# A change to a kernel

A Trainium2 kernel in raw Bass. Each change is traced through the code before it is run; then its result is given, and at the end why.

## The inputs

The reference program's inputs, by name, type and shape:

~~~text
x: float32 [2, 512, 256]
ctx_1024: float32 [2, 1024, 256]
mask_1x1xSxS2_ik0: int32 [1, 1, 512, 1024]
mask_BxSxS2_bk0: bool [2, 512, 1024]
L0_xattn_Wq: float32 [256, 256]
L0_xattn_bq: float32 [256]
L0_xattn_Wk: float32 [256, 256]
L0_xattn_bk: float32 [256]
L0_xattn_Wv: float32 [256, 256]
L0_xattn_bv: float32 [256]
L0_xattn_Wo: float32 [256, 256]
L0_xattn_bo: float32 [256]
L0_ffn_w_red: float32 [256, 16]
L0_ffn_wg: float32 [8, 16]
L0_ffn_W1: float32 [8, 256, 512]
L0_ffn_b1: float32 [8, 512]
L0_ffn_W2: float32 [8, 512, 256]
L0_ffn_b2: float32 [8, 256]
L1_xattn_Wq: float32 [256, 256]
L1_xattn_Wk: float32 [256, 256]
L1_xattn_Wv: float32 [256, 256]
L1_xattn_gq: float32 [256]
L1_xattn_bq: float32 [256]
L1_xattn_gk: float32 [256]
L1_xattn_bk: float32 [256]
L1_xattn_gv: float32 [256]
L1_xattn_bv: float32 [256]
L1_ffn_sg: float32 [704, 256]
L1_ffn_su: float32 [704, 256]
L1_ffn_sd: float32 [256, 704]
L1_ffn_rg: float32 [7, 704, 256]
L1_ffn_ru: float32 [7, 704, 256]
L1_ffn_rd: float32 [7, 256, 704]
L1_ffn_wr: float32 [7, 256]
L1_ffn_rb: float32 [7]
~~~

## The kernel

This version passes the check below. Parts that the changes do not touch are left out, as marked.

~~~python
from contextlib import ExitStack
import concourse.bass as bass
from concourse import mybir
F32 = mybir.dt.float32
BF16 = mybir.dt.bfloat16
I32 = mybir.dt.int32
U32 = mybir.dt.uint32
U8 = mybir.dt.uint8
ALU = mybir.AluOpType
ACT = mybir.ActivationFunctionType
AX = mybir.AxisListType.X
D = 256
H = 16
# ... lines 14 to 18 left out
NT = NB * S // 128
# ... lines 20 to 27 left out
EPS = 1e-5
# ... lines 29 to 31 left out
R_TOKEN, R_GATE, R_MORE, R_FIRST = D, D + 1, D + 2, D + 3
EXP0 = 2 * F0 + NJ0 * D
NG = 4
# ... lines 35 to 41 stand in the diff
    def up(self):
        self.n += 1
        return self.sem, 1
    def now(self):
        return self.sem, self.n
def build(nc, A, out):
# ... lines 48 to 50 left out
    def sem(name):
        if name not in made:
            made[name] = ctx.enter_context(nc.semaphore(name))
        return made[name]
    def sb(name, shape, dt):
        return ctx.enter_context(nc.sbuf_tensor(name, shape, dt))
    X = sb("X", [128, NT, D], F32)
# ... lines 58 to 83 left out
    W = sb("W", [128, 8 * SLOT], F32)
# ... lines 85 to 89 left out
    RB = [W[:, o:o + 2048].rearrange("p (t c) -> p t c", c=32 * H) for o in (a0 + 7168, a0 + 14336)]
    RW = W[:, a0 + 11264:a0 + 12288].rearrange("p (t c) -> p t c", c=D)
# ... lines 92 to 94 left out
    OB = W[:, a0 + 12288:a0 + 14336].rearrange("p (i q c) -> p i q c", i=2, c=D)
# ... lines 96 to 102 left out
    MIg = W[:, a0 + 8192:a0 + 9216].bitcast(I32)
    MUg = W[:, a0 + 8192:a0 + 8448].bitcast(U8)
    m0i = W[:, 0:4096].bitcast(I32).rearrange("p (q n) -> p q n", q=4)
# ... lines 106 to 113 left out
    BSZ = W[:, 16384:17408]
# ... lines 115 to 123 left out
    MV = sb("MV", [128, 32, 2], F32)
    ST = sb("ST", [128, 32, 6], F32)
    NW = sb("NW", [128, 5, 32], F32)
# ... lines 127 to 150 left out
    posi = sb("posi", [128, 2, NT], I32)
    posm = sb("posm", [128, 4], I32)
    gw = sb("gw", [128, 2, NT], F32)
# ... lines 154 to 189 left out
    NORMS = {True: ordered(["x0_0", "x0_1", "rows0_0", "rows0_1", "keys1", "vals1", "x1_0", "q1_0", "x1_1", "q1_1", "rows1_0",
                            "rows1_1"]),
             False: ordered(["x0_0", "x0_1", "rows0_0", "rows0_1", "x1_0", "x1_1", "rows1_0", "rows1_1"])}
    NORMS["again"] = ordered(["rows0_0", "x1_0", "q1_0"])
    NORM_SEM = {True: "stats", False: "stats", "again": "stats_again"}
    COLUMN = {"x0_0": 0, "x0_1": 4, "rows0_0": 8, "rows0_1": 12, "keys1": 16, "vals1": 20, "x1_0": 24, "q1_0": 28, "x1_1": 0,
              "q1_1": 4, "rows1_0": 8, "rows1_1": 12}
# ... lines 197 to 200 left out
        after = (["close1", "project1", "rows0_1", "x1_0", "q1_0"], ["rows1_1"])
# ... lines 202 to 217 left out
        seven += ["logits1_1", "ranks1"]
        return {6: ordered(six), 7: ordered(seven)}
    USES = bank_uses()
# ... lines 221 to 234 stand in the diff
        m, e = [], []
        for l in range(NB):
            m += [("top", l, 0, i) for i in range(8)] + [("top", l, 1, i) for i in range(4)]
            for n in range(STEPS):
                for gap in range(4):
# ... lines 240 to 242 left out
                    e += BESIDE_E.get((l, n, gap), [])
# ... lines 244 to 247 left out
    def e_bank(use):
        return 3 + (E_USES[use] - 1) % 3
# ... lines 250 to 253 left out
    def e_claim(use):
        if E_USES[use] > 3:
            pe.wait_ge(sem("e_free"), E_USES[use] - 3)
        return e_bank(use)
    def m_full(use):
        return sem("m_full"), M_USES[use]
    def e_full(use):
        return sem("e_full"), E_USES[use]
    def m_freed(use):
        return sem("m_free"), M_USES[use]
    def e_freed(use):
        return sem("e_free"), E_USES[use]
# ... lines 266 to 291 left out
    def turned_heads(bank, rows, g):
        for t in range(4):
            m = pe.transpose(PS[:, bank, t * 128:(t + 1) * 128], rows[:, t, 128 * g:128 * (g + 1)], ident[:, :])
        return m
    def heads(rows):
        return rows.rearrange("p (h v) -> p h v", v=32)[:, :, 0:HD]
    def by_head(row):
        return row.rearrange("p (h d) -> p h d", d=HD)
    def half(bank, j):
        return PS[:, bank, (j % 2) * 256:(j % 2 + 1) * 256]
    def projected(bank, j, wi, src, c):
        for k in range(2):
# ... lines 304 to 309 stand in the diff
    def inverse_root_steps(v, c0, n):
        var = MV[:, c0:c0 + n, 1]
        a, b, y, t = (NW[:, i, c0:c0 + n] for i in range(4))
        dve.tensor_scalar(a, var, EPS, -0.5, ALU.add, ALU.mult).then_inc(*v.up())
        settle(v, dve.tensor_scalar(b, var, EPS, None, ALU.add))
        settle(v, dve.tensor_scalar(y.bitcast(I32), b.bitcast(I32), -0.5, MAGIC, ALU.mult, ALU.add))
        for _ in range(3):
            yield
# ... lines 318 to 320 left out
    def aggregates(v, c0, srcs, come=None):
        n = len(srcs)
        for i in range(n):
            if come:
                dve.wait_ge(*come[i])
            dve.bn_stats(ST[:, c0 + i, :], srcs[i]).then_inc(*v.up())
            yield
        dve.wait_ge(*v.now())
        for i in range(n):
            dve.bn_aggr(MV[:, c0 + i, :], ST[:, c0 + i, :]).then_inc(*v.up())
        dve.wait_ge(*v.now())
    def moments(v, c0, srcs, come=None):
        n = len(srcs)
        yield from aggregates(v, c0, srcs, come)
        yield
        yield from inverse_root_steps(v, c0, n)
        return dve.scalar_tensor_tensor(NW[:, 4, c0:c0 + n], MV[:, c0:c0 + n, 0], -1.0, NW[:, 2, c0:c0 + n], ALU.mult, ALU.mult)
    def statistics(v, name, srcs, fast=True, come=None):
        last = yield from moments(v, COLUMN[name], srcs, come)
        last.then_inc(sem(NORM_SEM[fast]), 1)
        dve.wait_ge(sem(NORM_SEM[fast]), NORMS[fast][name])
    def settle_pool(p, ins):
        ins.then_inc(*p.up())
        pool.wait_ge(*p.now())
    def whole(steps):
        while True:
            try:
                next(steps)
            except StopIteration as end:
                return end.value
    def normal_dve(name, i, dst, src):
        c = COLUMN[name] + i
        return dve.tensor_scalar(dst, src, MV[:, c, 0:1], NW[:, 2, c:c + 1], ALU.subtract, ALU.mult)
    def normal_act(name, i, dst, src):
        c = COLUMN[name] + i
        return act.activation(dst, src, ACT.Identity, bias=NW[:, 4, c:c + 1], scale=NW[:, 2, c:c + 1])
# ... lines 357 to 400 left out
    def key_counts_rest(v, n, c, u):
# ... lines 402 to 404 left out
        yield
        settle(v, dve.tensor_tensor(u, u, c, ALU.mult))
        settle(v, dve.tensor_reduce(fsum[:, 3:4], u, AX, ALU.add))
        yield
        settle(v, dve.tensor_tensor(some, some, fsum[:, 3:4], ALU.add))
        settle(v, dve.tensor_scalar(some, some, 0.0, None, ALU.is_equal))
        yield
# ... lines 412 to 423 left out
    def sp_start():
        sp.dma_start(X[:, 0:4, :], x_v[:, 0:4, :]).then_inc(sem("x0"), 16)
        sp.dma_start(WH[:, 1, :, :], A["L0_xattn_WqH"].rearrange("(k p) n -> p k n", p=128)).then_inc(sem("wh1"), 16)
        sp.dma_start(X[:, 4:8, :], x_v[:, 4:8, :]).then_inc(sem("x1"), 16)
# ... lines 428 to 433 left out
    def pool_start():
# ... lines 435 to 442 left out
                           pattern=[[1, 128]], channel_multiplier=-1).then_inc(c, 1)
        for dst, pattern in ((iota_e, [[1, 16]]), (iota_j, [[128, 8]]), (iota_t, [[1, TILES1]])):
            pool.iota(dst[:, :], pattern=pattern, base=0, channel_multiplier=0,
# ... lines 446 to 454 stand in the diff
            pool.wait_ge(sem("bias_parts"), 2 * s + 1)
            pool.tensor_tensor(bsf, bsf, bsp[:, s, :], ALU.subtract).then_inc(sem("bias_parts"), 1)
            pool.wait_ge(sem("bias_parts"), 2 * s + 2)
            pool.tensor_copy(bsp[:, s + 1, :], bsf).then_inc(sem("bias_parts"), 1)
# ... lines 459 to 465 stand in the diff
        pool.iota(RB[1][:, 0, R_TOKEN:R_TOKEN + 1].bitcast(I32), pattern=[[0, 1]], base=NB * S, channel_multiplier=1
                  ).then_inc(sem("pads"), 1)
    def act_start():
# ... lines 469 to 477 left out
        act.wait_ge(sem("stats"), NORMS[True]["x0_0"])
        for i in (2, 3):
            normal_act("x0_0", i, XN[:, i, :], X[:, i, :]).then_inc(sem("xn"), 1)
# ... lines 481 to 485 left out
        act.wait_ge(sem("stats"), NORMS[True]["x0_1"])
        for i in (2, 3):
            normal_act("x0_1", i, XN[:, 4 + i, :], X[:, 4 + i, :]).then_inc(sem("xn"), 1)
# ... lines 489 to 510 left out
    def queries_turned(l, b, g, bank):
        return act.activation(QT[:, g, 512 * b:512 * b + 512], PS[:, bank, :], ACT.Identity, bias=cb[:, (0, 3)[l], g:g + 1],
                              scale=cols[:, 0, g:g + 1] if l == 0 else cb[:, 2, g:g + 1])
    def queries_out(l, n, bank):
        act.wait_ge(*at(l, "q_ps", n + 1))
        return queries_turned(l, n // 4, n % 4, bank)
    def pe_start():
# ... lines 518 to 523 left out
        pe.wait_ge(sem("consts"), CONSTS)
# ... lines 525 to 549 left out
    def dve_start():
# ... lines 551 to 559 left out
        dve.wait_ge(*v.now())
# ... lines 561 to 563 left out
        for b in range(NB):
            name = f"x0_{b}"
            dve.wait_ge(sem(f"x{b}"), 16)
            whole(statistics(v, name, [X[:, 4 * b + t, :] for t in range(4)]))
            for i in (0, 1):
                normal_dve(name, i, XN[:, 4 * b + i, :], X[:, 4 * b + i, :]).then_inc(sem("xn"), 1)
# ... lines 570 to 579 left out
        whole(key_counts_rest(v, 0, mc[0][:, 0, :], mt[0]))
        dve.wait_ge(sem("consts"), CONSTS)
# ... lines 582 to 586 left out
    def values(j):
# ... lines 588 to 590 left out
        dve.tensor_tensor(by_value(VV[:, j, :]), by_head(half(4 + j // 2, j)), by_head(BC[:, 0, :]), ALU.add
# ... lines 592 to 594 left out
    def dve_wg():
        dve.wait_ge(*m_full("wg"))
        ps = PS[:, m_bank("wg"), :]
# ... lines 598 to 604 stand in the diff
        y, t, a = (wgt[:, i, :] for i in range(3))
        settle_pool(p, pool.tensor_scalar(a, wgs[:, 2, :], 1e-8, None, ALU.max))
        settle_pool(p, pool.tensor_scalar(y.bitcast(I32), a.bitcast(I32), -0.5, MAGIC, ALU.mult, ALU.add))
        for _ in range(4):
            settle_pool(p, pool.tensor_tensor(t, y, y, ALU.mult))
            settle_pool(p, pool.tensor_tensor(t, t, a, ALU.mult))
            settle_pool(p, pool.tensor_scalar(t, t, -0.5, 1.5, ALU.mult, ALU.add))
            settle_pool(p, pool.tensor_tensor(y, y, t, ALU.mult))
# ... lines 613 to 616 left out
        for t in range(NT):
            pool.tensor_tensor(X[:, t, :], X[:, t, :], BC[:, 1, :], ALU.add).then_inc(sem("x_bo"), 1)
    def pe_scores(l, s, i):
        if s == STEPS:
            return
        b, g, use = s // 4, s % 4, ("top", l, s, i)
        r = 32 * (i % 4)
        if i == 0:
            if l == 0:
                pe.wait_ge(*at(0, "masked", min(s, 3) + 1))
            elif s > 3:
                pe.wait_ge(*e_freed(f"q1t1_{g}"))
        bank = m_claim(use)
        for q in range(2):
            c = 512 * b + 128 * (2 * (i // 4) + q)
            m = pe.matmul(PS[:, bank, q * FK:(q + 1) * FK], QT[r:r + 32, g, c:c + 128],
                          KT[r:r + 32, g, b * FK:(b + 1) * FK], start=True, stop=True)
        m.then_inc(sem("m_full"), 1)
    def pe_weights(l, s, k):
        b, g, i, use = s // 4, s % 4, HEADS_W[k], ("weights", l, s, k)
# ... lines 637 to 639 left out
        bank = e_claim(use)
        pe.matmul(PS[:, bank, :], KT[r:r + 32, g, b * FK + kb * 128:b * FK + (kb + 1) * 128],
                  QT[r:r + 32, g, 512 * b:512 * (b + 1)], start=True, stop=True).then_inc(sem("e_full"), 1)
# ... lines 643 to 650 left out
    def pe_outputs(l, s, kb):
# ... lines 652 to 656 left out
        pe.wait_ge(*e_freed(("weights", l, s, 4 * kb + 3)))
# ... lines 658 to 685 left out
    def rows_for(l, b):
        return [OB[:, b, i, :] if l == 0 else OB1[b][:, i, 0:D] for i in range(4)]
# ... lines 688 to 691 left out
    def turn_ring(use, rows):
        turn4(e_claim(use + "_0"), rows, 0).then_inc(sem("e_full"), 1)
# ... lines 694 to 698 left out
    def pe_beside(l, n, gap):
        if l == 0:
# ... lines 701 to 707 left out
            elif n in (1, 2) and gap in (1, 3):
                pe.wait_ge(sem("mu1"), 4 * n)
                bank = m_claim(f"count{n - 1}_{gap // 2}")
# ... lines 711 to 714 left out
            elif (n, gap) == (5, 3):
                pe.wait_ge(sem("wp_3"), 16)
                pe.wait_ge(*e_freed("close0_0"))
# ... lines 718 to 723 left out
            elif (n, gap) == (7, 2):
                pe.wait_ge(*e_freed("rows0_0_0"))
                pe.wait_ge(*m_freed("rows0_0_1"))
# ... lines 727 to 747 stand in the diff
        pe.wait_ge(*at(0, "qt", 4))
        for i in range(8):
            pe_scores(0, 0, i)
            if i % 2:
                queries_second(i // 2)
        pe_scores(0, 1, 0)
        pe_scores(0, 1, 1)
        pe_turn_max(0, 0)
        pe_scores(0, 1, 2)
        pe_scores(0, 1, 3)
        pe.wait_ge(*at(0, "qt", 8))
# ... lines 759 to 765 stand in the diff
                pe_scores(l, s, i)
            return
        for k in range(2):
# ... lines 769 to 776 stand in the diff
        pe_beside(l, n, 0)
        pe_pairs(l, n, 1)
        pe_outputs(l, n - 1, 1)
# ... lines 780 to 792 left out
        use = ("top", l, s, i)
# ... lines 794 to 801 left out
    def dve_divide(l, s, v):
# ... lines 803 to 806 left out
        dst = OB[:, b, :, 64 * g:64 * (g + 1)].rearrange("p q (j d) -> p q j d", d=HD)
        freed(7, dve.tensor_tensor(dst, o[:, :, :, 0:HD], bb(rlf[:, :, :], HD), ALU.mult))
    def add_projected(use, b):
        for j in range(2):
            dve.wait_ge(*full(6 + j, use))
            xj = X[:, 4 * b + 2 * j:4 * b + 2 * j + 2, :]
# ... lines 813 to 815 left out
    def add_outputs(v, b):
        x = X[:, 4 * b:4 * b + 4, :]
        dve.wait_ge(sem("free7"), USES[7][("turned", 1, 4 * b + 3)])
        settle(v, dve.tensor_tensor(x, x, OB[:, b, :, :], ALU.add))
    def rows_of(b):
        return [X[:, 4 * b + t, :] for t in range(4)]
    def combine(v, b):
        for t in range(4 * b, 4 * b + 4):
            dve.wait_ge(*got(t))
            dve.scalar_tensor_tensor(X[:, t, :], OB[:, b, t % 4, :], gw[:, 0, t:t + 1], X[:, t, :], ALU.mult, ALU.add
                                     ).then_inc(*v.up())
# ... lines 827 to 834 stand in the diff
            beside(i)
        dve_top(l, 1, 0)
        dve_top(l, 1, 1)
# ... lines 838 to 840 left out
    def dve_beside(l, n, gap):
        if l == 0:
# ... lines 843 to 848 left out
            elif (n, gap) == (5, 3):
                for j in range(2):
                    use, xj = f"project0_{j}", X[:, 2 * j:2 * j + 2, :]
                    dve.wait_ge(*m_full(use))
                    dve.tensor_tensor(xj, xj, PS[:, m_bank(use), :].rearrange("p (t c) -> p t c", c=D), ALU.add
                                      ).then_inc(sem("m_free"), 1)
# ... lines 855 to 879 stand in the diff
        use = f"count{b}_{hf}"
        dve.wait_ge(*m_full(use))
        ps = PS[:, m_bank(use), :]
# ... lines 883 to 887 left out
    def counts_rest(v, b):
# ... lines 889 to 891 left out
        yield
        yield from key_counts_rest(v, 1 + b, masked1[:, b, :], mt[1])
    def full_free(bank, use):
        return sem(f"free{bank}"), USES[bank][use]
    def act_weights(l, s, k):
        use = ("weights", l, s, k)
        act.wait_ge(*e_full(use))
        if s >= 2 and k == 0:
            act.wait_ge(*full(6, ("outputs", l, s - 2)))
        act.activation(PX[s % 2][:, HEADS_W[k], :], PS[:, e_bank(use), :], ACT.Exp).then_inc(sem("e_free"), 1)
# ... lines 902 to 908 left out
    def act_xt_ring(use, b):
        act.wait_ge(*e_full(use + "_0"))
        act.activation(XT[:, 0, 512 * b:512 * b + 512], PS[:, e_bank(use + "_0"), :], ACT.Copy).then_inc(sem("e_free"), 1)
# ... lines 912 to 917 left out
    def act_rows(l, b, fast=True):
        name = f"rows{l}_{b}"
        act.wait_ge(sem("stats"), NORMS[fast][name])
        for i in range(4):
            normal_act(name, i, rows_for(l, b)[i], X[:, 4 * b + i, :]).then_inc(sem("rows"), 1)
    def act_x1(b, fast=True):
        name = f"x1_{b}"
        act.wait_ge(sem("stats"), NORMS[fast][name])
        for i in range(4):
            normal_act(name, i, OB[:, b, i, :], X[:, 4 * b + i, :]).then_inc(sem("x1_rows"), 1)
# ... lines 928 to 933 left out
    def dve_rows(l, b):
        name = f"rows{l}_{b}"
# ... lines 936 to 945 stand in the diff
                q = 4 + 2 * n + gap // 2
                mask_cast(q, q + 1)
            elif (n, gap) == (5, 1):
                act_xt_ring("close0", 0)
# ... lines 950 to 975 stand in the diff
        for gap in range(4):
            act_weights(l, n, 2 * gap)
# ... lines 978 to 1050 left out
    def dve_general(l, v):
# ... lines 1052 to 1059 left out
        def normal_rows(gamma):
            whole(moments(v, 0, [half(2 + j // 2, j) for j in range(4)])).then_inc(*v.up())
            dve.wait_ge(*v.now())
# ... lines 1063 to 1075 left out
        for b in range(NB):
# ... lines 1077 to 1099 left out
            for c in range(2):
                turn()
                if l == 1:
                    normal_rows(True)
                    dve.wait_ge(*v.now())
# ... lines 1105 to 1117 left out
            for qb in range(4):
                for h in range(H):
                    turn()
                    dve.tensor_tensor(SMg, pair(0).rearrange("p a n -> p (a n)"), MBg[:, qb, :], ALU.add).then_inc(*v.up())
                    dve.wait_ge(*v.now())
# ... lines 1123 to 1151 left out
        dve.wait_ge(*v.now())
# ... lines 1153 to 1226 left out
    def gates_act(u):
        l, t0, nt, n, bank = ROUTINGS[u]
        act.wait_ge(sem("lg"), u + 1)
        if l == 0:
            act.activation(R1[:, t0:t0 + nt, :], LG[:, t0:t0 + nt, :], ACT.Exp).then_inc(sem("ex"), 1)
        else:
            act.activation(rs[:, 4, :], rs[:, 3, :], ACT.Exp).then_inc(sem("ex"), 1)
    def gates0(v, u):
        l, t0, nt, n, bank = ROUTINGS[u]
        dve.wait_ge(sem("ex"), u + 1)
        settle(v, dve.tensor_reduce(rs[:, 5, t0:t0 + nt], R1[:, t0:t0 + nt, :], AX, ALU.add))
        settle(v, dve.reciprocal(gw[:, 0, t0:t0 + nt], rs[:, 5, t0:t0 + nt]))
        yield
    def gates1(v):
# ... lines 1241 to 1244 left out
        for b in range(NB):
            ts = slice(4 * b, 4 * b + 4)
            dve.tensor_copy(OB1[b][:, :, R_GATE], gw[:, 1, ts]).then_inc(sem("gates1"), 1)
            dve.tensor_tensor(OB1[b][:, :, R_MORE], gw[:, 0, ts], gw[:, 1, ts], ALU.subtract).then_inc(sem("gates1"), 1)
# ... lines 1249 to 1304 left out
    def tables1(v):
# ... lines 1306 to 1316 left out
        dve.wait_ge(*v.now())
        dve.tensor_copy(tei[:, :], tef[:, :]).then_inc(sem("tiles"), 1)
        yield
    def scatter(u):
# ... lines 1321 to 1323 left out
        elif l:
            pool.wait_ge(sem("wz"), 16)
# ... lines 1326 to 1351 left out
        def up(i):
            pe.wait_ge(sem("xs_ready"), i + 1)
            if i < E0:
                pe.wait_ge(*at(0, f"w_{i}", 32))
            if i > 1:
                pe.wait_ge(sem("gelu"), NJ0 * (i - 1))
            for j in range(NJ0):
                if j == NJ0 // 2:
                    half(i, "up")
                for k in range(2):
                    o = expert(i) + k * F0 + j * 128
                    m = pe.matmul(PS[:, up_bank(i), j * 128:(j + 1) * 128], W[:, o:o + 128], XS0[:, i % 2, k, :],
                                  start=(k == 0), stop=(k == 1))
            m.then_inc(sem("up"), 1)
# ... lines 1366 to 1396 left out
            act.wait_ge(sem("up"), i + 1)
# ... lines 1398 to 1411 left out
                dve.wait_ge(sem("up"), i - 1)
# ... lines 1413 to 1421 left out
    def got(t):
        return sem(f"got_{t}"), 16
# ... lines 1424 to 1527 left out
        gate, up, rest = UPS_BANKS[r % 2]
# ... lines 1529 to 1551 left out
        gate, up, rest = UPS_BANKS[r % 2]
# ... lines 1553 to 1561 left out
        gate, up, rest = UPS_BANKS[r % 2]
# ... lines 1563 to 1578 left out
    def start_fast_dve():
# ... lines 1580 to 1587 left out
        for s in range(4):
            late = counts_rest(v, s - 2) if s > 1 else iter(())
            dve_step(0, s, v, late)
            whole(late)
    def fork(e, i, v=None):
# ... lines 1593 to 1595 left out
        second = (second_pe, lambda: second_dve(Steps(v.sem, v.n)), second_act, lambda: second_pool(TILES0), second_sp)[i]
# ... lines 1597 to 1606 left out
    def fast_pe():
# ... lines 1608 to 1627 left out
        def mid(i):
# ... lines 1629 to 1637 left out
            elif i == 15:
# ... lines 1639 to 1641 left out
                turned_heads(5, RB[0], 3).then_inc(sem("q_ps"), 1)
# ... lines 1643 to 1656 left out
        def beside(i):
# ... lines 1658 to 1662 left out
            elif 7 <= i < 11:
# ... lines 1664 to 1668 left out
                turned_heads(5, RB[0], i - 7).then_inc(sem("k_ps"), 1)
# ... lines 1670 to 1672 left out
            elif i == 14:
                taken(6, "q1_0")
                taken(7, "q1_0")
                turned_heads(5, RB[0], 0).then_inc(sem("q_ps"), 1)
# ... lines 1677 to 1692 left out
    def again_pe():
        ffn0_pe(OVER, nothing)
        pe.wait_ge(sem("again_rows"), 8)
        for k in range(2):
            turn4(6 + k, [OB[:, 0, j, :] for j in range(4)], k).then_inc(sem("again_turned"), 1)
# ... lines 1698 to 1702 left out
        for g in range(NG):
            turned_heads((5, 2, 0, 1)[g], RB[0], g).then_inc(sem("again_turned"), 1)
# ... lines 1705 to 1745 left out
    def fast_dve():
        v = Steps(sem("dve_fast"))
        empty = iter(())
# ... lines 1749 to 1751 left out
        def rows_early():
            dve.wait_ge(*m_freed("project0_1"))
            yield from statistics(v, "rows0_0", rows_of(0))
            yield from dve_rows(0, 0)
        dve.wait_ge(sem("x_bo"), NT)
        for s in range(4, 8):
            late = rows_early() if s == 6 else empty
            dve_step(0, s, v, late)
            whole(late)
        dve.wait_ge(sem("logits_ps"), 1)
        settle(v, logits_dve(0, 0, 4, 2))
        whole(choose_experts(v, 0))
        dve.wait_ge(sem("ranks"), 1)
        whole(places0(v, 0, (sem("ranked"), 1)))
# ... lines 1766 to 1769 left out
        whole(gates0(v, 0))
        def beside(i):
            if i == 0:
                add_projected("project1", 1)
                whole(statistics(v, "rows0_1", rows_of(1)))
            elif i == 2:
                dve_xt("rows0_1", 1)
            elif i == 3:
                dve.wait_ge(sem("logits_ps"), 2)
                settle(v, logits_dve(0, 4, 4, 5))
                whole(choose_experts(v, 1))
# ... lines 1781 to 1788 stand in the diff
            elif i == 6:
                dve.wait_ge(sem("nv_raw"), 2)
                whole(statistics(v, "vals1", [NV[:, j, :] for j in range(4)]))
            elif i == 8:
# ... lines 1793 to 1796 left out
                for j in range(4):
                    dve.tensor_tensor(by_value(VV[:, j, :]), by_head(NV[:, j, :]), by_head(BC[:, 1, :]), ALU.add
# ... lines 1799 to 1805 left out
            elif i == 11:
                dve.wait_ge(sem("kept"), 16)
                whole(combine(v, 0))
                whole(statistics(v, "x1_0", rows_of(0)))
                for j in range(2):
                    normal_dve("x1_0", j, OB[:, 0, j, :], X[:, j, :]).then_inc(sem("x1_rows"), 1)
            elif i == 12:
                dve_xt("x1_0", 0)
            elif i == 13:
                raw = [half(6 + j // 2, j) for j in range(4)]
                whole(statistics(v, "q1_0", raw, True, [full(6 + j // 2, "q1_0") for j in range(4)]))
                dve.wait_ge(sem("pads"), 3)
                normal_dve("q1_0", 2, heads(RB[0][:, 2, :]), by_head(half(7, 2))).then_inc(*v.up())
                freed(7, normal_dve("q1_0", 3, heads(RB[0][:, 3, :]), by_head(half(7, 3))))
# ... lines 1820 to 1826 left out
    def again_dve(v):
        dve.wait_ge(sem("restored"), 16)
        whole(statistics(v, "rows0_0", rows_of(0), "again"))
        ffn0_dve(OVER, nothing)
        for t in range(4):
            dve.wait_ge(sem("again_got"), 64)
            dve.scalar_tensor_tensor(X[:, t, :], OB[:, 0, t, :], gw[:, 0, t:t + 1], X[:, t, :], ALU.mult, ALU.add).then_inc(*v.up())
        dve.wait_ge(*v.now())
        whole(statistics(v, "x1_0", rows_of(0), "again"))
# ... lines 1836 to 1838 left out
        whole(statistics(v, "q1_0", [half(6 + j // 2, j) for j in range(4)], "again"))
        dve.wait_ge(sem("again_xt"), 2 + NG)
        turns = 2 + NG
        for n in range(12):
# ... lines 1843 to 1849 left out
            dve.wait_ge(sem("again_turned"), turns)
            q, c = 2 * (i // 4), 32 * (i % 4) + ROW_MAX
            dve.tensor_reduce(NM[:, g, q:q + 2, c], PS[:, 0, :].rearrange("p (q n) -> p q n", q=2), AX, ALU.max
# ... lines 1853 to 1873 stand in the diff
        def beside1(n):
            if n == 0:
                dve_divide(1, 6, v)
                dve_divide(1, 7, v)
                add_outputs(v, 1)
                whole(statistics(v, "rows1_1", rows_of(1)))
# ... lines 1880 to 1884 left out
            elif n == 4:
# ... lines 1886 to 1888 left out
                whole(choose_experts(v, 2))
            elif n == 5:
                gates1(v)
                dve.wait_ge(*full(7, "ranks1"))
                whole(places1(v, full_free(7, "ranks1")))
                whole(tables1(v))
        shared_dve(beside1)
    def fast_act():
# ... lines 1897 to 1899 left out
        gates_act(0)
# ... lines 1901 to 1904 left out
        act_xt("close1", (6, 7), 1)
        def beside(i):
            if i == 1:
# ... lines 1908 to 1915 stand in the diff
                for j in range(4):
                    normal_act("keys1", j, heads(RB[0][:, j, :]), by_head(KW[:, j, :])).then_inc(sem("nk_rows"), 1)
            elif i == 6:
                act.wait_ge(sem("stats"), NORMS[True]["vals1"])
                for j in range(4):
                    normal_act("vals1", j, NV[:, j, :], NV[:, j, :]).then_inc(sem("nv_rows"), 1)
            elif i == 11:
                act.wait_ge(sem("stats"), NORMS[True]["x1_0"])
                for j in (2, 3):
                    normal_act("x1_0", j, OB[:, 0, j, :], X[:, j, :]).then_inc(sem("x1_rows"), 1)
            elif i == 12:
                act_xt("x1_0", (6,), 0)
            elif i == 13:
                act.wait_ge(sem("stats"), NORMS[True]["q1_0"])
                act.wait_ge(sem("pads"), 3)
                normal_act("q1_0", 0, heads(RB[0][:, 0, :]), by_head(half(6, 0))).then_inc(sem("q1_half"), 1)
                freed(6, normal_act("q1_0", 1, heads(RB[0][:, 1, :]), by_head(half(6, 1))))
            elif i == 14:
                queries_out(1, 0, 5).then_inc(sem("qt"), 1)
                act.wait_ge(*full(6, "q1t0_1"))
                freed(6, queries_turned(1, 0, 1, 6))
            elif i == 15:
                act.wait_ge(*full(7, "q1t0_2"))
# ... lines 1939 to 1944 stand in the diff
        fork(act, 2)
    def again_act():
        act.wait_ge(sem("stats_again"), 1)
        for i in range(4):
            normal_act("rows0_0", i, OB[:, 0, i, :], X[:, i, :]).then_inc(sem("again_rows"), 1)
        ffn0_act(OVER, nothing)
        act.wait_ge(sem("stats_again"), 2)
        for i in range(4):
            normal_act("x1_0", i, OB[:, 0, i, :], X[:, i, :]).then_inc(sem("again_rows"), 1)
# ... lines 1954 to 1956 left out
        for j in range(4):
            normal_act("q1_0", j, heads(RB[0][:, j, :]), by_head(half(6 + j // 2, j))).then_inc(sem("again_rows"), 1)
        for g in range(NG):
            act.wait_ge(sem("again_turned"), 3 + g)
            queries_turned(1, 0, g, (5, 2, 0, 1)[g]).then_inc(sem("again_xt"), 1)
    def second_act():
# ... lines 1963 to 1966 left out
        def beside1(n):
# ... lines 1968 to 1971 left out
            elif n == 4:
                gates_act(2)
        shared_act(beside1)
    def fast_pool():
# ... lines 1976 to 1978 left out
        pool.memset(RB[0], 0.0).then_inc(sem("pads"), 1)
# ... lines 1980 to 1982 left out
        for t in range(4):
            gather0(t, posm[:, t:t + 1], E0).then_inc(got(t)[0], 16)
# ... lines 1985 to 1991 left out
        for t in range(4):
            gather0(t, posi[:, 0, t:t + 1], 4 * TILES0).then_inc(sem("again_got"), 16)
    def second_pool(ntile):
# ... lines 1995 to 2000 stand in the diff
    def experts_sp(ntile):
        for e in range(E0):
            load0(e)
        pad = RB[1][:, 0, 0:D]
# ... lines 2005 to 2007 left out
        sp.dma_start(out[NB * S:, :], pad).then_inc(sem("begun"), 16)
        sp.dma_start(xs1.rearrange("(t p) c -> p t c", p=128),
                     RB[1][:, 0, 0:ROW1].unsqueeze(1).to_broadcast([128, TILES1, ROW1])).then_inc(sem("wz"), 16)
    def fast_sp():
# ... lines 2012 to 2020 left out
        sp.dma_start(xk, X[:, 0:4, :]).then_inc(sem("kept"), 16)
        ffn0_sp(MAIN, {0: (sem("scattered"), SCATTERED[0]), E0: (sem("scattered"), SCATTERED[1])})
        fork(sp, 4)
    def again_sp():
        sp.wait_ge(sem("stats"), NORMS[True]["q1_0"])
        sp.dma_start(X[:, 0:4, :], xk).then_inc(sem("restored"), 16)
        sp.dma_start(xs[TILES0 * 128:, :].rearrange("(t p) c -> p t c", p=128),
                     RB[1][:, 0, 0:D].unsqueeze(1).to_broadcast([128, 3 * TILES0, D])).then_inc(sem("refilled"), 16)
        ffn0_sp(OVER, {TILES0: (sem("again_scattered"), 128)})
    def second_sp():
        for t in range(4, 8):
            sp.wait_ge(*got(t))
# ... lines 2033 to 2035 left out
    def general_pe():
# ... lines 2037 to 2048 left out
        for b in range(NB):
            pe.wait_ge(sem("x1_rows"), 4 * b + 4)
            for k in range(2):
                turn4(6 + k, [OB[:, b, j, :] for j in range(4)], k).then_inc(sem("turned"), 1)
# ... lines 2053 to 2064 left out
    def general_dve():
        v = Steps(sem("dve_general"))
        dve.wait_ge(*m_full(("top", 0, 5, 3)))
        dve.wait_ge(*e_full(("weights", 0, 3, 7)))
        dve.wait_ge(*e_freed(("weights", 0, 3, 7)))
# ... lines 2070 to 2079 left out
        def routing(u):
            whole(choose_experts(v, u))
            dve.wait_ge(sem("ranks"), u + 1)
            if u == 2:
                whole(places1(v, (sem("ranked"), 3)))
                whole(tables1(v))
            else:
                whole(places0(v, u, (sem("ranked"), u + 1)))
# ... lines 2088 to 2126 left out
    def general_pool():
# ... lines 2128 to 2131 left out
        for t in range(NT):
            gather0(t, posi[:, 0, t:t + 1], 4 * TILES0).then_inc(got(t)[0], 16)
        pool.wait_ge(sem("stats"), NORMS[False]["rows1_0"])
# ... lines 2135 to 2137 left out
    def general_sp():
# ... lines 2139 to 2142 left out
        for t in range(NT):
            sp.wait_ge(*got(t))
# ... lines 2145 to 2162 left out
    def tiles1(n):
# ... lines 2164 to 2183 left out
        def act_way():
# ... lines 2185 to 2191 left out
            act.dma_start(o_v[:, 0:4, :], X[:, 0:4, :]).then_inc(sem("begun"), 16)
# ... lines 2193 to 2197 left out
            act.dma_start(o_v[:, 4:8, :], X[:, 4:8, :]).then_inc(sem("begun"), 16)
# ... lines 2199 to 2202 left out
        def dve_way():
            v = Steps(sem("dve_routed"))
# ... lines 2205 to 2209 left out
            def take_slots(r):
# ... lines 2211 to 2214 left out
                dve.tensor_copy(slots[:, r, 0:1].bitcast(I32), row[:, R_TOKEN:R_TOKEN + 1].bitcast(I32)).then_inc(sem("slots"), 1)
# ... lines 2216 to 2226 left out
        def pool_way():
            pool.wait_ge(sem("begun"), 48)
# ... lines 2229 to 2264 left out
    sp.wait_ge(sem("begun"), 48)
# ... lines 2266 to 2282 left out
def laid_out(i, np):
# ... lines 2284 to 2303 left out
    whole = F1 // 128 * 128
# ... lines 2305 to 2324 left out
~~~

## The check

Each version is built for the chip and then run in the instruction-level simulator with its race detector on. The run must end, and the outputs must be finite and agree with the reference within bounds. A version can fail by a data race, a semaphore race, a deadlock, NaN or inf, wrong values, a read of memory that it has not written, or a refusal by the build. The simulator fills memory that was never written with NaN and refuses most reads of bytes that still belong to an earlier tile.

## Change 1, to the kernel above

~~~diff
--- before.py
+++ after.py
@@ -35,7 +35,7 @@
 ROW_MAX, ROW_MASK = HD, HD + 1
 COLS = 11
 MAGIC = float(0x5F3759DF)
-CONSTS = 11
+CONSTS = 12
 class Steps:
     def __init__(self, sem, n=0):
         self.sem, self.n = sem, n
@@ -221,14 +221,15 @@
     HEADS_W = (2, 3, 0, 1, 6, 7, 4, 5)
     BESIDE_M = {(0, 0, 1): ["wg"], (0, 1, 1): ["count0_0"], (0, 1, 3): ["count0_1"], (0, 2, 1): ["count1_0"],
                 (0, 2, 3): ["count1_1"], (0, 5, 1): ["close0_1"], (0, 5, 3): ["project0_0", "project0_1"],
-                (0, 7, 1): ["rows0_0_1"], (1, 1, 1): ["x1_1_1"]}
-    BESIDE_E = {(0, 5, 1): ["close0_0"], (0, 7, 1): ["rows0_0_0"], (1, 1, 1): ["x1_1_0"], (1, 1, 3): ["q1_1_0", "q1_1_1"],
-                (1, 3, 0): ["q1t1_0"], (1, 3, 1): ["q1t1_1"], (1, 3, 3): ["q1t1_2"], (1, 4, 3): ["q1t1_3"]}
+                (0, 7, 1): ["rows0_0_1"], (1, 1, 3): ["x1_1_1"]}
+    BESIDE_E = {(0, 5, 1): ["close0_0"], (0, 7, 1): ["rows0_0_0"], (1, 1, 3): ["x1_1_0"], (1, 2, 0): ["q1_1_0", "q1_1_1"],
+                (1, 3, 1): ["q1t1_0"], (1, 3, 3): ["q1t1_1"], (1, 4, 1): ["q1t1_2"], (1, 5, 1): ["q1t1_3"]}
+    LATE_HEADS = ((3, 1), (3, 3), (4, 1), (5, 1))
     def tops_of(l, n, gap):
-        if (l, n, gap) in ((1, 2, 2), (1, 2, 3), (1, 3, 0)):
+        if (l, n, gap) in ((1, 2, 2), (1, 2, 3), (1, 3, 0), (1, 3, 1)):
             return []
-        if (l, n) == (1, 3):
-            return [(4, i) for i in range(4 * gap - 4, 4 * gap)] if gap < 3 else [(5, i) for i in range(4)]
+        if (l, n, gap) in ((1, 3, 2), (1, 3, 3), (1, 4, 0), (1, 4, 1)):
+            return [(n + 1, 4 * (gap % 2) + i) for i in range(4)]
         s, first = (n + 1, 4 + 2 * gap) if gap < 2 else (n + 2, 2 * gap - 4)
         return [(s, i) for i in (first, first + 1) if s < STEPS]
     def ring_uses():
@@ -304,6 +305,7 @@
             m = pe.matmul(half(bank, j), src[:, k, c:c + 128], WP[:, wi, k, :], start=(k == 0), stop=(k == 1))
         return m
     own = Steps(sem("dve_own"))
+    pool_own = Steps(sem("pool_early"))
     def settle(v, ins):
         ins.then_inc(*v.up())
         dve.wait_ge(*v.now())
@@ -446,9 +448,9 @@
                       allow_small_or_imprecise_dtypes=True).then_inc(c, 1)
         pool.memset(one8[:, :], 1.0).then_inc(c, 1)
         pool.memset(NM[:, :, :, :], 0.0).then_inc(c, 1)
+        pool.memset(BSZ, 0.0).then_inc(c, 1)
         pool.wait_ge(c, CONSTS - 1)
         pool.memset(iota_j[:, 0:1], -1.0).then_inc(c, 1)
-        pool.memset(BSZ, 0.0).then_inc(sem("bs_zero"), 1)
         pool.wait_ge(sem("small"), 16)
         pool.tensor_copy(bsp[:, 0, :], bsf).then_inc(sem("bias_parts"), 1)
         for s in range(2):
@@ -459,7 +461,7 @@
         pool.wait_ge(sem("bias_parts"), 5)
         pool.dma_start(bd.rearrange("s e n -> e s n"), bsp).then_inc(sem("bd"), 16)
         pool.wait_ge(sem("bd"), 16)
-        pool.wait_ge(sem("bs_zero"), 1)
+        pool.wait_ge(c, CONSTS)
         pool.dma_start(BS[0:3, :], bd.rearrange("s e n -> s (e n)")).then_inc(sem("bs"), 16)
         pool.memset(RB[1], 0.0).then_inc(sem("pads"), 1)
         pool.wait_ge(sem("pads"), 1)
@@ -598,7 +600,7 @@
         dve.tensor_copy(b1c[:, :], ps[:, 24:56]).then_inc(sem("b1"), 1)
         dve.tensor_copy(wgs[:, :, :].rearrange("p a e -> p (a e)"), ps[:, 0:24]).then_inc(sem("m_free"), 1)
     def early_pool():
-        p = Steps(sem("pool_early"))
+        p = pool_own
         pool.wait_ge(sem("small2"), 80)
         pool.tensor_tensor(wgq[:, :], wgT[:, :], wgT[:, :], ALU.mult).then_inc(sem("wg_sq"), 1)
         pool.wait_ge(*m_freed("wg"))
@@ -727,21 +729,19 @@
                 pe.wait_ge(sem("wgc"), 2)
                 logits_pe(0, 0, 4, 2).then_inc(sem("logits_ps"), 1)
         else:
-            if (n, gap) == (1, 1):
+            if (n, gap) == (1, 3):
                 pe.wait_ge(sem("x1_rows"), 8)
                 turn_ring("x1_1", rows_for(0, 1))
-            elif (n, gap) == (1, 3):
+            elif (n, gap) == (2, 0):
                 pe.wait_ge(*e_freed("x1_1_0"))
                 pe.wait_ge(*m_freed("x1_1_1"))
                 for j in range(2):
                     project_half(e_claim(f"q1_1_{j}"), j, 2, 1).then_inc(sem("e_full"), 1)
-            elif (n, gap) == (3, 0):
-                pe.wait_ge(sem("q1_rows"), 4)
-                turned_heads(e_claim("q1t1_0"), RB[1], 0).then_inc(sem("e_full"), 1)
-            elif (n, gap) == (3, 1):
-                turned_heads(e_claim("q1t1_1"), RB[1], 1).then_inc(sem("e_full"), 1)
-            elif n in (3, 4) and gap == 3:
-                turned_heads(e_claim(f"q1t1_{n - 1}"), RB[1], n - 1).then_inc(sem("e_full"), 1)
+            elif (n, gap) in LATE_HEADS:
+                g = LATE_HEADS.index((n, gap))
+                if g == 0:
+                    pe.wait_ge(sem("q1_rows"), 4)
+                turned_heads(e_claim(f"q1t1_{g}"), RB[1], g).then_inc(sem("e_full"), 1)
             elif (n, gap) == (7, 1):
                 turn_rows(1, 0)
     def pe_first():
@@ -759,7 +759,7 @@
         pe.wait_ge(sem("vals"), 4)
     def pe_pairs(l, n, gap):
         tops = tops_of(l, n, gap)
-        if gap % 2:
+        if gap % 2 or len(tops) > 2:
             pe_weights(l, n, 2 * gap)
             pe_weights(l, n, 2 * gap + 1)
             for s, i in tops:
@@ -769,8 +769,6 @@
             for s, i in tops[k:k + 1]:
                 pe_scores(l, s, i)
             pe_weights(l, n, 2 * gap + k)
-        for s, i in tops[2:]:
-            pe_scores(l, s, i)
     def pe_step(l, n):
         pe_pairs(l, n, 0)
         pe_turn_out(l, n - 2)
@@ -827,8 +825,39 @@
             yield
         dve.wait_ge(*v.now())
     def queries_begun(v):
-        yield from combine(v, 1)
-        yield from statistics(v, "x1_1", rows_of(1))
+        yield from gates0(v, 1)
+        for t in range(4, 8):
+            dve.wait_ge(*got(t))
+            settle(v, dve.scalar_tensor_tensor(X[:, t, :], OB[:, 1, t % 4, :], gw[:, 0, t:t + 1], X[:, t, :], ALU.mult, ALU.add))
+            dve.bn_stats(ST[:, COLUMN["x1_1"] + t % 4, :], X[:, t, :]).then_inc(*v.up())
+            yield
+        aggregated(v, "x1_1")
+        yield
+    def queries_norm(v):
+        dve.wait_ge(*e_freed("q1_1_1"))
+        for j in range(4):
+            dve.bn_stats(ST[:, COLUMN["q1_1"] + j, :], RW[:, j, :]).then_inc(*v.up())
+            yield
+        aggregated(v, "q1_1")
+        yield
+    def aggregated(v, name):
+        dve.wait_ge(*v.now())
+        for i in range(COLUMN[name], COLUMN[name] + 4):
+            dve.bn_aggr(MV[:, i, :], ST[:, i, :]).then_inc(sem("aggregated"), 1)
+    def deviations_pool(p, name, n):
+        c = slice(COLUMN[name], COLUMN[name] + 4)
+        less, b, y, t, shift = (NW[:, i, c] for i in range(5))
+        pool.wait_ge(sem("aggregated"), n)
+        pool.tensor_scalar(less, MV[:, c, 0], -1.0, None, ALU.mult).then_inc(*p.up())
+        settle_pool(p, pool.tensor_scalar(b, MV[:, c, 1], EPS, None, ALU.add))
+        settle_pool(p, pool.tensor_scalar(y.bitcast(I32), b.bitcast(I32), -0.5, MAGIC, ALU.mult, ALU.add))
+        for _ in range(3):
+            settle_pool(p, pool.tensor_tensor(t, y, y, ALU.mult))
+            settle_pool(p, pool.tensor_tensor(t, t, b, ALU.mult))
+            settle_pool(p, pool.tensor_scalar(t, t, -0.5, 1.5, ALU.mult, ALU.add))
+            settle_pool(p, pool.tensor_tensor(y, y, t, ALU.mult))
+        pool.wait_ge(sem("stats"), NORMS[True][name] - 1)
+        pool.tensor_tensor(shift, less, y, ALU.mult).then_inc(sem("stats"), 1)
     def dve_first(l, beside):
         for i in range(8):
             dve_top(l, 0, i)
@@ -855,25 +884,32 @@
             elif (n, gap) == (7, 1):
                 dve_xt_ring("rows0_0", 0)
         else:
-            if (n, gap) == (1, 1):
+            if (n, gap) == (1, 3):
                 dve_xt_ring("x1_1", 1)
+            elif (n, gap) == (3, 1):
+                dve.wait_ge(sem("stats"), NORMS[True]["q1_1"])
+                dve.wait_ge(sem("wz"), 16)
+                for j in range(2):
+                    normal_dve("q1_1", j, heads(RB[1][:, j, :]), by_head(RW[:, j, :])).then_inc(sem("q1_rows"), 1)
             elif (n, gap) == (7, 1):
                 rows_taken_dve(1, 0)
-    def dve_step(l, n, v, late, pieces=1, since=0):
+    def dve_step(l, n, v, late, pieces=None):
         for gap in range(4):
             tops = tops_of(l, n, gap)
             for k, (s, i) in enumerate(tops):
                 if gap == 1 and n > 1 and k == len(tops) - 1:
                     dve_divide(l, n - 2, v)
                 dve_top(l, s, i)
-                if gap >= since:
-                    for _ in range(pieces):
-                        next(late, None)
+                if pieces is None:
+                    next(late, None)
             if gap == 1 and n > 1 and not tops:
                 dve_divide(l, n - 2, v)
             if gap == (3 if (l, n) == (1, 3) else 2) and n + 1 < STEPS:
                 dve_add_max(l, n + 1)
             dve_beside(l, n, gap)
+            if pieces:
+                for _ in range(pieces[gap]):
+                    next(late, None)
         if (l, n) == (0, 0):
             mask_keys(0, 3)
     def dve_counts(b, hf):
@@ -936,10 +972,6 @@
         for i in range(4):
             normal_dve(name, i, rows_for(l, b)[i], X[:, 4 * b + i, :]).then_inc(sem("rows"), 1)
             yield
-    def act_late_queries(g):
-        use = f"q1t1_{g}"
-        act.wait_ge(*e_full(use))
-        queries_turned(1, 1, g, e_bank(use)).then_inc(sem("e_free"), 1)
     def act_beside(l, n, gap):
         if l == 0:
             if n < 2 and gap in (0, 2):
@@ -950,26 +982,26 @@
             elif (n, gap) == (7, 1):
                 act_xt_ring("rows0_0", 0)
         else:
-            if (n, gap) == (1, 0):
+            if (n, gap) == (1, 1):
                 act_x1(1)
-            elif (n, gap) == (1, 1):
+            elif (n, gap) == (1, 3):
                 act_xt_ring("x1_1", 1)
-            elif (n, gap) == (1, 3):
+            elif (n, gap) == (2, 0):
                 for j in range(2):
                     use = f"q1_1_{j}"
                     act.wait_ge(*e_full(use))
                     act.activation(RW[:, 2 * j:2 * j + 2, :], PS[:, e_bank(use), :].rearrange("p (t c) -> p t c", c=D), ACT.Copy
                                    ).then_inc(sem("e_free"), 1)
-            elif (n, gap) == (3, 0):
-                act.wait_ge(sem("stats"), NORMS[True]["q1_1"])
-                act.wait_ge(sem("wz"), 16)
-                for j in range(4):
-                    normal_act("q1_1", j, heads(RB[1][:, j, :]), by_head(RW[:, j, :])).then_inc(sem("q1_rows"), 1)
-                act_late_queries(0)
-            elif (n, gap) == (3, 1):
-                act_late_queries(1)
-            elif n in (3, 4) and gap == 3:
-                act_late_queries(n - 1)
+            elif (n, gap) in LATE_HEADS:
+                g = LATE_HEADS.index((n, gap))
+                if g == 0:
+                    act.wait_ge(sem("stats"), NORMS[True]["q1_1"])
+                    act.wait_ge(sem("wz"), 16)
+                    for j in (2, 3):
+                        normal_act("q1_1", j, heads(RB[1][:, j, :]), by_head(RW[:, j, :])).then_inc(sem("q1_rows"), 1)
+                use = f"q1t1_{g}"
+                act.wait_ge(*e_full(use))
+                queries_turned(1, 1, g, e_bank(use)).then_inc(sem("e_free"), 1)
             elif (n, gap) == (7, 1):
                 rows_taken_act(1, 0)
     def act_step(l, n):
@@ -1781,8 +1813,6 @@
             elif i == 4:
                 dve.wait_ge(sem("ranks"), 2)
                 whole(places0(v, 1, (sem("ranked"), 2)))
-            elif i == 7:
-                whole(gates0(v, 1))
             elif i == 5:
                 dve.wait_ge(sem("nk_raw"), 2)
                 whole(statistics(v, "keys1", [KW[:, j, :] for j in range(4)]))
@@ -1853,21 +1883,16 @@
                               ).then_inc(sem("again_xt"), 1)
     def second_dve(v):
         empty = iter(())
-        def queries_norm():
-            dve.wait_ge(*e_freed("q1_1_1"))
-            yield from statistics(v, "q1_1", [RW[:, j, :] for j in range(4)])
         def rows_early():
+            dve.wait_ge(sem("stats"), NORMS[True]["q1_1"])
             yield from statistics(v, "rows1_0", rows_of(0))
             yield from dve_rows(1, 0)
-        begun = queries_begun(v)
-        for s in range(8):
-            late = begun if s < 2 else queries_norm() if s == 2 else rows_early() if s == 6 else empty
-            if s == 0:
-                dve_step(1, s, v, late, 1, 2)
-                continue
-            if s == 1:
-                whole(late)
-            dve_step(1, s, v, late, 2 if s == 2 else 1)
+        late = queries_begun(v)
+        dve_step(1, 0, v, late, (0, 1, 2, 2))
+        whole(late)
+        for s in range(1, 8):
+            late = queries_norm(v) if s == 2 else rows_early() if s == 6 else empty
+            dve_step(1, s, v, late, (0, 2, 3, 0) if s == 2 else None)
             whole(late)
             if s == 5:
                 add_outputs(v, 0)
@@ -1908,8 +1933,6 @@
                 act_rows(0, 1)
             elif i == 2:
                 act_xt("rows0_1", (6,), 1)
-            elif i == 4:
-                gates_act(1)
             elif i == 5:
                 act.wait_ge(sem("stats"), NORMS[True]["keys1"])
                 act.wait_ge(sem("pads"), 3)
@@ -1939,6 +1962,7 @@
                 freed(7, queries_turned(1, 0, 2, 7))
                 act.wait_ge(*at(1, "q_ps", 2))
                 queries_turned(1, 0, 3, 5).then_inc(sem("qt"), 1)
+                gates_act(1)
             if 7 <= i < 11:
                 keys_out(1, i - 7, 5)
         ffn0_act(MAIN, beside)
@@ -1995,6 +2019,9 @@
         stored(pool, ntile)
         for t in range(4, NT):
             gather0(t, posi[:, 0, t:t + 1], ntile).then_inc(got(t)[0], 16)
+        p = Steps(pool_own.sem, pool_own.n)
+        deviations_pool(p, "x1_1", 4)
+        deviations_pool(p, "q1_1", 8)
         pool.wait_ge(*e_full("q1_1_1"))
         tokens1()
         scatter(2)
~~~

### Trace

1. The diff in order, without judgement.
 - `CONSTS` goes from 11 to 12.
 - `BESIDE_M`, `BESIDE_E`, new `LATE_HEADS`, `tops_of`: the places of x1_1, q1_1, q1t1 and of the tops of steps 4 and 5 in the M and E rings (PSUM, E banks 3 to 5).
 - New `pool_own` on semaphore `pool_early`; `early_pool` uses it.
 - `BSZ` memset now counts on `c`; `bs_zero` disappears.
 - `pe_beside`, `pe_pairs`: the same moves on PE.
 - `queries_begun`, `queries_norm`, `aggregated`, `deviations_pool`: the Newton steps for x1_1 and q1_1 go to Pool, with new semaphore `aggregated`; touched are ST, MV, NW columns 0 to 7.
 - `dve_beside`: x1_1 moves, and DVE now writes RB[1] rows 0 and 1.
 - `dve_step`: `pieces` becomes a tuple per gap.
 - `act_beside`: moves; ACT writes RB[1] rows 2 and 3.
 - `gates0(v, 1)` and `gates_act(1)` move later.
 - `second_dve`, `second_pool`: call the new parts.

2. Consts. In the passing code 10 increments precede `pool.wait_ge(c, CONSTS - 1)`, and `iota_j[:, 0:1]` gives the 11th. Now the `BSZ` memset makes 11 before a wait for 11, and the `iota_j` memset makes 12. Can the zeroing still be in flight when the DMA writes `BS[0:3, :]`? `pool.wait_ge(c, CONSTS)` needs all 12, the BSZ one among them. This closes. No printed wait names `bs_zero` any longer; left-out lines cannot be checked.

3. Tops for l=1. (2,0) gives (3,4),(3,5); (2,1) gives (3,6),(3,7); (2,2), (2,3), (3,0), (3,1) give none. (3,2) gives `(n+1, 4*0+i)` = (4,0..3); (3,3) gives (4,4..7); (4,0) gives (5,0..3); (4,1) gives (5,4..7); (4,2) falls through to (6,0),(6,1). Each top appears once, in order, and PE, DVE and the ring all take the list from `tops_of`.

4. Are late queries ready when scores read QT? `pe_scores` waits `e_freed(f"q1t1_{g}")` at i=0, s>3. Step 4 starts at (3,2), head 0 is turned at (3,1). Step 5 starts at (4,0), head 1 at (3,3). Step 6 starts at (4,2), head 2 at (4,1). Step 7 starts at (5,2), head 3 at (5,1). Every turn is earlier in PE's queue than the scores that wait for it, so no self-wait.

5. Maxima. `dve_add_max(1, 4)` stands in gap 3 of step 3, after the `dve_top` loop, which now finishes (4,7) in that same gap. The other steps end their tops in gap 1 and add in gap 2: n=4 ends (5,7) in gap 1. Could PE turn the maxima before issuing the gap-3 scores and deadlock? The call of `pe_turn_max` in `pe_step` is in left-out lines. The visible pattern (`pe_first` issues two scores of the next step, then turns) and the DVE's place after the gap's tops both put the turn behind the gap's pairs. This stays a residual risk, not a finding.

6. `pe_pairs` with four tops now issues both weights and then the scores, at (3,2) and (4,0). E order stays weights 2·gap, 2·gap+1; M order stays the tops. The weights of step 4 need the max added in DVE (3,3), which depends on no score of (4,0). No cycle.

7. Rings. At (1,3) PE turns x1_1_0 in E and x1_1_1 in M; ACT and DVE free them at (1,3). At (2,0) PE waits for both frees, then claims q1_1_0 and q1_1_1, and ACT copies them to RW at (2,0). `BESIDE_E` lists exactly (1,1,3), (1,2,0), (1,3,1), (1,3,3), (1,4,1), (1,5,1), equal to the PE and ACT branches; `BESIDE_M` has (1,1,3). The tables agree.

8. `queries_begun` in step 0 with (0,1,2,2): gap 1 does gates0, gap 2 does t=4 and 5, gap 3 does t=6 and 7; then `whole(late)` runs `aggregated`. Each X update is settled before its `bn_stats`, and `dve.wait_ge(*v.now())` covers the stats before `bn_aggr`. gates0 waits `ex` >= 2, from ACT at i=15, before the fork. No printed line of the fast path reads `gw` column 0 for tiles 4 to 7 before this later code; again_dve uses tiles 0 to 3. LG and R1 keep their slices through the printed code between.

9. `queries_norm` in step 2 with (0,2,3,0): gap 1 waits `e_freed("q1_1_1")` and does two stats, gap 2 does two stats and the aggregation. The ACT copy that frees it is at (2,0), which needs DVE's freeing at (1,3). Earlier, so no cycle.

10. Pool. `wait_ge(sem("aggregated"), 4)`, then 8: four `bn_aggr` each, all from DVE in order. `less` increments `p` without its own wait; the next settle waits for the count including it, so it has landed before `shift`. The GPSIMD page of the Trainium skill warns that consecutive Pool instructions need completion waits when another core's partitions are read; here each step is waited on anyway. The operands are SBUF (MV, NW), so the PSUM ban is not touched. The arithmetic: b=var+eps, y=magic−b/2, t=−0.5·y²·b+1.5, y·=t, shift=−mean·y, in NW rows 2 and 4, the rows `normal_act` reads. The integer magic form already runs on Pool in `early_pool`.

11. `stats`. x1_1 is 9, q1_1 is 10, rows1_0 is 11. Pool waits 8, increments to 9; waits 9, increments to 10. Could DVE increment to 11 early and satisfy ACT's wait? `rows_early` now begins with `dve.wait_ge(sem("stats"), NORMS[True]["q1_1"])`. No.

12. `pool_early` count. `Steps(pool_own.sem, pool_own.n)` continues from early_pool's final count, and a copy is made per traced fork branch, so each branch starts at the same value. Waits cannot be met by old increments.

13. Does Pool waiting for aggregated 8 block something DVE needs? Gathers for t=4..7 are issued before `deviations_pool`. What follows it is tokens1 and scatter(2); scatter belongs to routing 2. The old wait for `e_full("q1_1_1")` already held those back until q1_1. No cycle appears.

14. RB[1] written by DVE at (3,1). Pads: fast_dve waited `pads` 3 at i=13. The DMA reading RB[1] for xs1 is covered by `wz` 16. What of the `out[NB * S:, :]` DMA, which reads `pad` and is counted on `begun`? It is on the same SP queue ahead of the wz DMA; the DMA page says a later completed descriptor on one engine's queue implies the earlier ones have finished reading. Whether both use the same engines depends on left-out shapes for `out`, but `wz` is a 128-partition transfer, using all 16 engines, so it covers each one. RW rows 0 and 1: DVE waited e_freed. `q1_rows` totals 2+2=4, as PE waits. MV and NW row 2 are covered by stats 10.

15. ACT at (1,1) waits stats 9, fed by DVE before step 1 and by Pool. DVE's feed does not need ACT's x1 rows. x1_rows reaches 8 before PE's wait at (1,3).

16. Weighing: no fault follows from printed lines. The riskiest new access is the shared `stats`/NW handover to Pool, closed by `pool.wait_ge(sem("stats"), NORMS[True][name] - 1)` with the new wait in `rows_early`. What remains is the unseen place of `pe_turn_max` at (1,3) and any left-out user of removed names. The forecast is a pass.

Verdict before the run: it passes the check (chance of passing: 80 in 100).

### Result

The version passed the check. It also gave the right result on a Trainium2 chip.

## Why change 1 passed

A near version deadlocked:

~~~text
DeadlockException: Deadlock detected!
simulate(): machine quiescent with 25 timeline(s) still parked — deadlock:
  core 0 I-32060: parked on SemWait { wait: SyncWait { sync_type: semaphore, id: 141, ant_name: Some("flag"), wait_mode: sem_ge_imm, wait_value: Some(1), wait_reg: None }, receive_overhead_ns: 0 }
  core 0 I-490: parked on SemWait { wait: SyncWait { sync_type: semaphore, id: 104, ant_name: Some("turned"), wait_mode: sem_ge_imm, wait_value: Some(2), wait_reg: None }, receive_overhead_ns: 7 }
[cut]
~~~

From that version to this one:

~~~diff
--- before.py
+++ after.py
@@ -449,7 +449,7 @@
         pool.memset(one8[:, :], 1.0).then_inc(c, 1)
         pool.memset(NM[:, :, :, :], 0.0).then_inc(c, 1)
+        pool.memset(BSZ, 0.0).then_inc(c, 1)
         pool.wait_ge(c, CONSTS - 1)
         pool.memset(iota_j[:, 0:1], -1.0).then_inc(c, 1)
-        pool.memset(BSZ, 0.0).then_inc(c, 1)
         pool.wait_ge(sem("small"), 16)
         pool.tensor_copy(bsp[:, 0, :], bsf).then_inc(sem("bias_parts"), 1)
~~~

The easiest place to break is Pool's own count on `c`. With `CONSTS = 12`, `pool.wait_ge(c, CONSTS - 1)` asks for 11. The old constant of 11 and its wait for 10 show ten increments before that line. The eleventh is now `pool.memset(BSZ, 0.0).then_inc(c, 1)`, placed before the wait; the `iota_j` memset after it gives the twelfth. The same count orders the zeroing of `BSZ` before the DMA into `BS[0:3, :]`, through `pool.wait_ge(c, CONSTS)`.

The near version differs only in the place of that line: its memset raised `c` too, but stood after the wait. Ten increments then meet a wait for 11, and the `iota_j` and `BSZ` memsets that could add to the count both stand behind the wait on the same queue. Pool stops there. Waits such as `pe.wait_ge(sem("consts"), CONSTS)` and `dve.wait_ge(sem("consts"), CONSTS)` stay unmet, and later work starves. The message fits: the machine is quiescent with 25 timelines parked, among them waits on `flag` and on `turned` for 2. The printed part does not name Pool's wait, so that pairing is likely, drawn from the count. The rule comes from the code: an in-order queue cannot pass a wait whose missing increment it must itself issue later.

The trace in hindsight. The forecast was right. Step 2 decided the point on which the near version fails: 10 + 1 = 11 before the wait, 12 after the `iota_j` memset. Steps 10 and 11 close the Pool handover: `stats` goes 8, 9, 10, and `rows_early` waits for 10 before 11 is raised. Step 5 rested on the left-out place of the `pe_turn_max` call, and step 2 left open unseen waits on `bs_zero`; the pass shows that neither stops this version. Step 14 left the shapes of the `out` transfer open and relied on the skill's read-order rule for one engine's queue; the chip run gave the right result there as well.

To carry over. When a total used in a wait such as `CONSTS - 1` is raised, count the increments issued before that wait on the same queue, and check that the added one stands before it and goes to that semaphore.
